# A change to a kernel

A Trainium2 kernel in raw Bass. Each change is traced through the code before it is run; then its result is given, and at the end why.

## The inputs

From the reference program:

~~~python
kernel_name = 'mk_decoder_preln_d2_seqx_r8_fa7af5'
~~~

The reference program's inputs, by name, type and shape:

~~~text
x: float32 [32, 64, 512]
ctx_4096: float32 [32, 64, 512]
mask_1x1xSxS2_ff0: float32 [1, 1, 64, 64]
mask_SxS2_bk0: bool [64, 64]
L0_attn_q_weight: float32 [512, 512]
L0_attn_q_scale: float32 [512]
L0_attn_k_weight: float32 [128, 512]
L0_attn_k_scale: float32 [128]
L0_attn_v_weight: float32 [128, 512]
L0_attn_v_scale: float32 [128]
L0_attn_o_weight: float32 [512, 512]
L0_attn_o_scale: float32 [512]
L0_xattn_Wq: float32 [4096, 512]
L0_xattn_Wk: float32 [1024, 512]
L0_xattn_Wv: float32 [1024, 512]
L0_xattn_Wo: float32 [512, 4096]
L0_xattn_q_norm_w: float32 [128]
L0_xattn_k_norm_w: float32 [128]
L0_ffn_c1_w: float32 [16, 512]
L0_ffn_c2_w: float32 [1792, 16]
L0_ffn_w1: float32 [1792, 512]
L0_ffn_w2t: float32 [1792, 512]
L1_attn_Wqkv: float32 [512, 544]
L1_attn_Wo: float32 [512, 512]
L1_xattn_w_q: float32 [512, 512]
L1_xattn_w_k: float32 [128, 512]
L1_xattn_w_v: float32 [128, 512]
L1_xattn_w_out: float32 [512, 512]
L1_ffn_weight: float32 [512, 512]
L1_ffn_lora_A: float32 [8, 512, 16]
L1_ffn_lora_B: float32 [8, 16, 512]
L1_ffn_gw1: float32 [32, 512]
L1_ffn_gb1: float32 [32]
L1_ffn_ln_gamma: float32 [32]
L1_ffn_ln_beta: float32 [32]
L1_ffn_gw2: float32 [8, 32]
L1_ffn_gb2: float32 [8]
~~~

## The kernel

This version passes the check below. Parts that the changes do not touch are left out, as marked.

~~~python
from contextlib import ExitStack
import numpy as np
import concourse.bass as bass
from concourse import mybir
F32 = mybir.dt.float32
F32R = mybir.dt.float32r
U8 = mybir.dt.uint8
ALU = mybir.AluOpType
ACT = mybir.ActivationFunctionType
AX_X = mybir.AxisListType.X
P = 128
D = 512
KC = D // P
TOK = 2048
TILES = TOK // P
ST = 4
STOK = ST * P
NST = TILES // ST
SEQ = 64
SB = STOK // SEQ
HD = 16
CH = P // HD
# ... lines 23 to 26 left out
        self.sem, self.base, self.per = sem, base, per
    def at(self, i, k):
        return i * self.per + (self.base + k)
    def before(self, i):
        return i * self.per + self.base
class Signals:
# ... lines 33 to 35 left out
    def get(self, name, per, passes, had=0):
        sig = Sig(self.sems[name], self.total[name] - had, per)
        self.total[name] += per * passes - had
        return sig
# ... lines 40 to 48 left out
    def sig(self, name, per=1, passes=NST, had=0):
        return self.signals.get(name, per, passes, had)
# ... lines 51 to 62 left out
        last = eng.matmul(out, a, b, start=(n == 0), stop=(n == len(steps) - 1))
    return last
def x_tile(X, i, t):
    at = i % NST if isinstance(i, int) else i
    return X[:, bass.ds((at * ST + t) * D, D)]
class LayerNorm:
    FIRST = {name: n + 1 for n, name in enumerate(
        ("stat0", "aggr0", "stat1", "aggr1", "inv0", "stat2", "aggr2", "inv1", "stat3", "aggr3", "inv2", "inv3"))}
    def __init__(self, mem, X, ident, eps, wrap=0, width=STOK, xn=None, by_tile=False, groups=NST, kept=None, had=False,
                 small=None):
# ... lines 73 to 93 left out
        self.turned = mem.sig("xn_turned", ST, groups, ST if had else 0)
# ... lines 95 to 136 left out
    def normed(self, eng, i, t):
        if t == 0:
            eng.wait_ge(self.stat.sem, self.stat.at(i, 2 * ST + 1))
            eng.wait_ge(self.turned.sem, self.turned.before(i))
# ... lines 141 to 146 left out
    def tensor_turn(self, eng, i, t, bank):
# ... lines 148 to 151 left out
        last.then_inc(self.turned.sem, 1)
# ... lines 153 to 156 left out
    def scalar_hi(self, eng, i, t, bank):
        eng.wait_ge(self.turned.sem, self.turned.at(i, t + 1))
        eng.activation(self._part(self.buffers(i)[0] if self.in_other else self.hi, t), bank[:, :].rearrange("p (k n) -> p k n", k=KC),
                       ACT.Copy).then_inc(self.hi_ready.sem, 1)
# ... lines 161 to 174 left out
def small_attention(nc, signals, kinds, X, consts, drams, prefix, early=None, out=None, lead=None):
    ident, eps, ones, headmask = consts["ident"], consts["eps"], consts["ones"], consts["headmask"]
    sign, pair = kinds == ("sign",), kinds == ("alibi", "cross")
    assert sign or pair
    NG = NST * len(kinds)
    kind = [kinds[i // NST] for i in range(NG)]
    NX = NG + (NST if pair else 0)
    NP = 2 * ST
    RING = 8
    LAG = 3
    PTS = 4
    LASTP = NP * NG
    plan = attention_plan(NG, pair)
    SLOTS = len(plan)
    with ExitStack() as ctx:
        mem = Memory(ctx, nc, prefix, signals)
# ... lines 191 to 205 left out
        qT = mem.sb("qT", [P, 2, KC, STOK])
        Kbd = mem.sb("Kbd", [P, 2, SB, 4, SEQ])
        vT = mem.sb("vT", [P, STOK])
        Vbd = mem.sb("Vbd", [P, 2, SB, 4, 2 * HD])
        T = mem.sb("T", [P, RING, CH, SEQ])
        mx = mem.sb("row_max", [P, 4, CH])
        rs = mem.sb("row_sum", [P, 2, 2 * CH])
        ri = mem.sb("row_inv", [P, 2, 2, CH])
        PT = mem.sb("PT", [P, PTS, 2, 2, P])
# ... lines 215 to 218 left out
        if sign:
# ... lines 220 to 232 left out
            EARLY = {2 * NP + n: n for n in range(3 * KC)}
        S = [mem.ps2(f"S{n}") for n in range(2)]
        G = [mem.ps(f"G{n}") for n in range(2)]
        TP = mem.ps("TP")
        O = mem.ps("O")
        n_small = 16 * (2 if sign else 4)
        small = mem.sig("small_landed", n_small, 1)
        w_landed = [mem.sig(f"weight_landed_{n}", 16, 1 if sign else 3, 16 if pair and n < 3 else 0) for n in range(4)]
        w_hi = mem.sig("weights_hi", 4 if sign else 27, 1, len(LEAD) if pair else 0)
        w_lo = mem.sig("weights_lo", 0 if sign else 25, 1, len(LEAD) if pair else 0)
# ... lines 243 to 253 left out
        PRE = 5 if sign else 2
        pre = mem.sig("prologue_vector", PRE, 1)
        pre_pool = mem.sig("prologue_pool", 7 if sign else 1, 1)
        def sig(name, per):
            return mem.sig(name, per, NG)
        k_done, kbd_ready = sig("k_product", 1), sig("kbd_ready", 1)
# ... lines 260 to 266 stand in the diff
        norm_ready = sig("probabilities", 2 * NP)
        max_ready = sig("row_max_ready", 2 * NP)
# ... lines 269 to 275 stand in the diff
        if pair:
            ctx_landed = mem.sig("ctx_landed", 32)
            cth_ready, ctl_ready = mem.sig("ctx_hi_ready", KC), mem.sig("ctx_lo_ready", KC)
        PK = lambda w: w[:, :, :]
        raws = [(rk, Wk), (rq, Wq), (rv, Wv), (ro, Wo)]
        if sign:
            pieces = {(0, name): (PK(raw), [PK(w[0])], n) for n, (name, (raw, w)) in enumerate(zip("kqvo", raws))}
            piece_order = [(0, name) for name in "kqvo"]
        else:
# ... lines 285 to 288 left out
            piece_order = [(0, name) for name in ("k", "q0", "q1", "q2", "q3", "v", "o0", "o1", "o2", "o3")]
            piece_order += [(1, name) for name in ("k", "q0", "v", "q1", "q2", "q3", "o0", "o1", "o2", "o3")]
            piece_order += [(2, name) for name in ("k", "q0", "v", "q1", "q2", "q3", "o")]
# ... lines 292 to 297 left out
        def weight_slots(s):
            found = [(1, name) for at, name in ((NP * 2 + 3, "k"), (NP * 2 + 4, "q0"), (NP * 2 + 5, "v"), (NP * 2 + 7, "q1"),
                                                (NP * 3 + 1, "q2"), (NP * 3 + 2, "q3"), (NP * 4 + 5, "o0"), (NP * 4 + 5, "o1"),
                                                (NP * 4 + 5, "o2"), (NP * 4 + 5, "o3")) if at == s]
            found += [(2, name) for at, name in ((NP * 6 + 3, "k"), (NP * 6 + 4, "q0"), (NP * 6 + 5, "v"), (NP * 6 + 6, "q1"),
# ... lines 303 to 343 left out
        def taken_early(s, part):
            if s >= SLOTS - 1 or s >= LASTP:
                return []
            rows = [item for item in filled(s, 1) if item[1][0] == "x"]
# ... lines 348 to 350 left out
            free = all(item in ys for item in filled(s, 0))
# ... lines 352 to 377 left out
        def _(eng):
# ... lines 379 to 399 left out
            else:
                for half in range(2):
                    eng.dma_start(table[half * SEQ:(half + 1) * SEQ, :, :, :, :], drams[0]["alibi"])\
                       .then_inc(small.sem, 16)
                    eng.dma_start(mraw[half * SEQ:(half + 1) * SEQ, :], drams[1]["mask"]).then_inc(small.sem, 16)
# ... lines 405 to 409 left out
                for i in range(NST, NG):
                    for half in range(2):
                        if i > NST or half > 0:
                            eng.wait_ge(cth_ready.sem, cth_ready.at(i - NST, 2 * half))
                            eng.wait_ge(ctl_ready.sem, ctl_ready.at(i - NST, 2 * half))
# ... lines 415 to 426 left out
        def _(eng):
            def keep(item):
# ... lines 429 to 440 left out
                elif name == "k":
                    eng.wait_ge(k_done.sem, k_done.at(i, 1))
                    for h in range(4):
                        m = headmask[:, h:h + 1]
                        last = eng.activation(Kbd[:, i % 2, :, h, :], bank[:, :].rearrange("p (b s) -> p b s", b=SB),
                                              ACT.Copy, scale=m)
                    last.then_inc(kbd_ready.sem, 1)
                elif name[0] == "q":
# ... lines 449 to 452 left out
                    eng.activation(qT[:, i % 2, c, :], bank[:, :], ACT.Copy,
                                   scale=qs[:, c:c + 1] if sign else HD ** -0.5).then_inc(q_ready.sem, 1)
                elif name == "vt":
                    eng.wait_ge(vt_done.sem, vt_done.at(i, 1))
                    eng.activation(vT[:, :], bank[:, :], ACT.Copy).then_inc(vt_ready.sem, 1)
                elif name == "vp":
# ... lines 459 to 461 left out
                    for e in range(2):
                        rows = slice(e * SEQ, (e + 1) * SEQ)
                        last = eng.activation(Vbd[rows, i % 2, :, :, e * HD:(e + 1) * HD],
                                              bank[rows, :].rearrange("p (b j d) -> p b j d", b=SB, j=4), ACT.Copy)
                    last.then_inc(v_ready.sem, 1)
            def exponent(u):
                eng.wait_ge(sub_ready.sem, sub_ready.at(0, u + 1))
                eng.activation(T[:, u % RING, :, :], T[:, u % RING, :, :], ACT.Exp).then_inc(exp_ready.sem, 1)
# ... lines 470 to 481 stand in the diff
                               scale=scp[:, KC + 1:KC + 2] if sign else 1.0).then_inc(oh_ready.sem, 1)
            def weight_hi(g, name):
                raw, w, n = pieces[g, name]
                eng.wait_ge(w_landed[n].sem, w_landed[n].at(g, 16))
                used = NST * g - 1
                if g > 0 and name == "k":
# ... lines 488 to 494 left out
                eng.activation(w[0], raw, ACT.Sign if sign else ACT.Copy).then_inc(w_hi.sem, 1)
# ... lines 496 to 499 left out
            def stage_context(i, k):
# ... lines 501 to 503 left out
                eng.activation(cth[:, k, :], craw[:, k % 2, :], ACT.Copy).then_inc(cth_ready.sem, 1)
# ... lines 505 to 530 left out
            for s in range(SLOTS):
# ... lines 532 to 551 left out
                if sign and s in EARLY:
                    n = EARLY[s]
                    eng.wait_ge(e_landed.sem, e_landed.at(0, 32 if n < 2 * KC else 48))
                    eng.activation(early_of[n][0], early_of[n][2], ACT.Copy).then_inc(e_hi.sem, 1)
# ... lines 556 to 565 left out
        def _(eng):
# ... lines 567 to 576 left out
            def shift(u):
                eng.wait_ge(max_ready.sem, max_ready.at(0, u + 1))
# ... lines 579 to 581 left out
            eng.memset(Vbd[:, :, :, :, :], 0.0).then_inc(pre_pool.sem, 1)
# ... lines 583 to 588 left out
            def add_chunks(n, dst, count):
                raw, _ = raws[n]
                eng.wait_ge(w_abs.sem, w_abs.at(0, n + 1))
                eng.tensor_tensor(dst, raw[:, 0, :], raw[:, 1, :], ALU.add).then_inc(pre_pool.sem, 1)
                eng.tensor_tensor(raw[:, 2, :], raw[:, 2, :], raw[:, 3, :], ALU.add).then_inc(pre_pool.sem, 1)
                eng.wait_ge(pre_pool.sem, pre_pool.at(0, count + 2))
                eng.tensor_tensor(dst, dst, raw[:, 2, :], ALU.add).then_inc(pre_pool.sem, 1)
            if sign:
# ... lines 597 to 599 left out
                def add_y(i, t):
                    eng.wait_ge(y_added.sem, y_added.at(i, 2 * t + 1))
                    xt = x_tile(X, i, t)
                    eng.tensor_tensor(xt, xt, ysc, ALU.add).then_inc(y_added.sem, 1)
# ... lines 604 to 618 left out
            else:
                for s in range(SLOTS):
                    if s < LASTP:
# ... lines 622 to 626 left out
                    if 0 < s < LASTP + 1:
# ... lines 628 to 634 left out
                    for i in range(NST, NG):
                        for k in stage_slots(i).get(s, ()):
                            stage_context(i, k)
                experts.pool_rest(eng)
        @block.vector
        def _(eng):
            count = [0]
            def step(ins):
                count[0] += 1
                ins.then_inc(pre.sem, 1)
# ... lines 645 to 674 stand in the diff
                eng.wait_ge(exp_ready.sem, exp_ready.at(0, 2 * s + 2))
                eng.reduce_sum(rs[:, s % 2, :], T[:, at:at + 2, :, :].rearrange("p u h s -> p (u h) s"), AX_X)\
                   .then_inc(summed.sem, 1)
                eng.wait_ge(summed.sem, summed.at(0, s + 1))
                if s >= 2:
                    eng.wait_ge(norm_ready.sem, norm_ready.at(0, 2 * s - 2))
                eng.reciprocal(ri[:, s % 2, :, :].rearrange("p u h -> p (u h)"), rs[:, s % 2, :])\
                   .then_inc(inv_ready.sem, 1)
            def low_o(n):
                t = n % ST
                eng.wait_ge(oh_ready.sem, oh_ready.at(0, n + 1))
                src = O[:, :].rearrange("p (c n) -> p c n", c=KC)
                if sign:
                    eng.scalar_tensor_tensor(ol[:, t % 2, :, :], src, scp[:, KC + 1:KC + 2],
                                             oh[:, t % 2, :, :].bitcast(F32), ALU.mult, ALU.subtract)\
                       .then_inc(ol_ready.sem, 1)
                else:
                    eng.tensor_tensor(ol[:, t % 2, :, :], src, oh[:, t % 2, :, :].bitcast(F32), ALU.subtract)\
                       .then_inc(ol_ready.sem, 1)
            def take(item):
# ... lines 695 to 708 left out
                elif name[0] == "y":
# ... lines 710 to 715 left out
                    else:
                        eng.tensor_tensor(xt, xt, bank[:, :], ALU.add).then_inc(y_added.sem, 1)
            def weight_sum(n, dst):
                raw, _ = raws[n]
                eng.wait_ge(w_abs.sem, w_abs.at(0, n + 1))
                eng.reduce_sum(dst[:, :], PK(raw).rearrange("p k n -> p n k"), AX_X).then_inc(w_sum.sem, 1)
# ... lines 722 to 802 left out
        def _(eng):
# ... lines 804 to 812 left out
            def make(item):
# ... lines 814 to 817 left out
                if item in had_by:
                    sig, count = freed(had_by[item])
                    eng.wait_ge(sig.sem, count)
                elif bank_no[item] >= len(G):
                    eng.wait_ge(s_read.sem, s_read.at(0, 2 * LASTP))
# ... lines 823 to 853 left out
                elif name == "vt":
# ... lines 855 to 859 left out
                elif name == "vp":
                    eng.wait_ge(vt_ready.sem, vt_ready.at(i, 1))
                    cols = ident[:, :].rearrange("p (j e d) -> p e j d", e=2, d=HD)
                    for b in range(SB):
                        for e in range(2):
                            last = eng.matmul(bank[e * SEQ:(e + 1) * SEQ, b * SEQ:(b + 1) * SEQ],
                                              vT[:, b * SEQ:(b + 1) * SEQ], cols[:, e, :, :], start=True, stop=True,
                                              tile_position=(0, e * SEQ))
                    last.then_inc(v_done.sem, 1)
                else:
                    t = int(name[1])
                    eng.wait_ge(oh_ready.sem, oh_ready.at(i, t + 1))
                    eng.wait_ge(ol_ready.sem, ol_ready.at(i, t + 1))
                    if i % NST == 0 and t == 0:
                        weights_ready(i, "o" if sign else "o3")
                    products(eng, bank[:, :], [((oh[:, t % 2, k, :], ol[:, t % 2, k, :]),
                                                part(Wo, lambda w: w[:, k, :])) for k in range(KC)])\
# ... lines 877 to 899 stand in the diff
                if u >= 1:
                    eng.wait_ge(pt_ready.sem, pt_ready.at(0, u))
# ... lines 902 to 923 stand in the diff
                eng.wait_ge(w_sum.sem, w_sum.at(0, 2))
                eng.wait_ge(pre_pool.sem, pre_pool.at(0, 4))
                for c in range(KC):
                    eng.matmul(O[:, c:c + 1], sum_q[:, c * P:(c + 1) * P], ones[:, 0:1], start=True, stop=True)
                eng.matmul(O[:, KC:KC + 1], sum_k[:, :], ones[:, 0:1], start=True, stop=True)
                eng.matmul(O[:, KC + 1:KC + 2], sum_v[:, :], ones[:, 0:1], start=True, stop=True)\
                    .then_inc(pre_pe.sem, 1)
            if sign:
                eng.wait_ge(constants.sem, constants.at(0, 32))
            for item in order[:len(first)]:
                make(item)
                if sign and item[1] == "q0":
                    sum_scales()
# ... lines 937 to 948 stand in the diff
                    make(item)
            def free(n):
                sig, count = freed(last_in[n])
                eng.wait_ge(sig.sem, count)
            if pair:
                experts.tensor_rest(eng, TP, O, banks, free, lambda: weights_ready(NG, "o"))
LEAD = ("k", "q0", "q1", "q2", "q3", "v")
def attention_plan(groups, experts):
    n = 2 * ST
    plan = []
    for i in range(groups + 1):
# ... lines 960 to 962 left out
        if i == 0:
            a[0], b[0] = [(0, "q2")], [(0, "q3")]
            a[1], b[1] = [(0, "vt")], [(j, "x0"), (j, "x1")]
            a[2], b[2] = [(0, "vp")], [(j, "x2"), (j, "x3")]
            a[3], b[3] = [(j, "k")], [(j, "q0")]
        elif j < groups:
# ... lines 969 to 977 stand in the diff
            for t in range(1, ST):
                if j < groups or experts:
                    a[2 * t - 1].append((i - 1, f"y{t}"))
                else:
                    b[2 * t - 2].append((i - 1, f"y{t}"))
        if j == groups and not experts:
            b[6].append((i, "y0"))
        if j == groups and experts:
            a[7] = [(i, "y0")]
# ... lines 987 to 991 left out
        at, y = n * groups, groups - 1
# ... lines 993 to 1014 left out
def sparse_ffn(nc, signals, X, consts, a, lead, nexts):
    NU = ST * NQ
    NORM = 6
    ROOMS = 3
    with ExitStack() as ctx:
        mem = Memory(ctx, nc, "ffn", signals)
# ... lines 1021 to 1032 left out
        I = [mem.ps(f"I{n}") for n in range(2)]
        H = [mem.ps(f"H{n}") for n in range(2)]
        TP = [mem.ps(f"TP{n}") for n in range(2)]
# ... lines 1036 to 1101 left out
        def _(eng):
            def high(n):
                r = n % ROOMS
                eng.wait_ge(landed[r].sem, landed[r].at(0, 16 * use(n)))
                eng.activation(pieces[n][2][0], raw(n), ACT.Copy).then_inc(w_hi.sem, 1)
            def keep_r(i):
                eng.wait_ge(r_done.sem, r_done.at(i, 1))
                eng.activation(rT[:, :], H[0][:, :], ACT.Copy).then_inc(r_ready.sem, 1)
            def next_high(name):
# ... lines 1111 to 1113 left out
                eng.activation(w[0], src, ACT.Copy).then_inc(next_hi.sem, 1)
# ... lines 1115 to 1120 left out
            def scalar_pass(i, more, fresh):
                for s in range(2, NU + 2):
# ... lines 1123 to 1135 left out
                    eng.activation(hh[:, u % 2, 0:n], TP[u % 2][:, 0:n], ACT.Copy).then_inc(hh_ready.sem, 1)
# ... lines 1137 to 1174 left out
        def _(eng):
# ... lines 1176 to 1179 left out
            def add_last_y(i, at):
                eng.wait_ge(o_done.sem, o_done.before(i))
                xt = x_tile(X, at, ST - 1)
                eng.tensor_tensor(xt, xt, Y[(ST - 1) % 2][:, :], ALU.add).then_inc(y_added.sem, 1)
            def vector_pass(i, more, fresh, before):
# ... lines 1185 to 1191 left out
                for s in range(NU + 3):
# ... lines 1193 to 1239 left out
                    if s - 8 == NQ * t and 0 <= t < ST - 1:
                        eng.wait_ge(o_done.sem, o_done.at(i, NQ * (t + 1)))
                        xt = x_tile(X, i, t)
                        eng.tensor_tensor(xt, xt, Y[t % 2][:, :], ALU.add).then_inc(y_added.sem, 1)
# ... lines 1244 to 1253 left out
        def second(eng, i, u, inside=None):
# ... lines 1255 to 1344 left out
class Experts:
# ... lines 1346 to 1351 left out
        self.tmp, self.rows, self.spread, self.tw = room["tmp"], room["rows"], room["spread"], room["weighted"]
        self.th, self.tl = room["hi"], room["lo"]
        at = {"landing": 0, "work": 0}
# ... lines 1355 to 1387 left out
        self.count = 0
# ... lines 1389 to 1416 left out
    def store(self, eng):
        rows = self.out.rearrange("(t p) d -> p t d", p=P)
# ... lines 1419 to 1426 left out
    def x_part(self, m, k, at=slice(0, STOK)):
# ... lines 1428 to 1467 left out
    def scalar_keep(self, eng, m, name, bank):
        if name == "ta":
            eng.wait_ge(self.a_done.sem, self.a_done.at(m, 1))
            eng.activation(self.tmp[:, m, :], bank[:, :], ACT.Copy, scale=1.0 / RANK).then_inc(self.a_kept.sem, 1)
        elif name == "ga":
# ... lines 1473 to 1475 left out
            eng.activation(self.rows[0:GW, m % 2, :], bank[0:GW, :], ACT.Copy).then_inc(self.r_kept.sem, 1)
        elif name == "gt":
            self.keep_hT(eng, 0, bank)
    def keep_hT(self, eng, b, bank):
# ... lines 1480 to 1483 left out
        eng.activation(self.hT[:, 0:n], bank[:, 0:n], ACT.Copy).then_inc(self.ht_kept.sem, 1)
# ... lines 1485 to 1494 left out
    def step(self, eng, ins):
        self.count += 1
        ins.then_inc(self.gch.sem, 1)
        eng.wait_ge(self.gch.sem, self.gch.at(0, self.count))
    def vector_take(self, eng, m, name, bank):
# ... lines 1500 to 1509 left out
        elif name[0] == "m":
# ... lines 1511 to 1513 left out
            eng.tensor_tensor(xt, xt, bank[:, :], ALU.add).then_inc(self.m_added.sem, 1)
# ... lines 1515 to 1680 left out
NG = 8
NH = 4
# ... lines 1683 to 1685 left out
def cross_attention(nc, signals, X, consts, a, early, room, lead):
    ident, eps = consts["ident"], consts["eps"]
    NU = 2
    ROWS = 2 * NH
# ... lines 1690 to 1692 left out
    QC = 32
# ... lines 1694 to 1698 left out
    with ExitStack() as ctx:
        mem = Memory(ctx, nc, "xat", signals)
        ch, cl, Wkv = early
        Wq, Wo, raw, raw_kv, PT, oh = (room[name] for name in ("Wq", "Wo", "raw", "raw_kv", "PT", "oh"))
        qT = mem.sb("qT", [P, NH, STOK])
# ... lines 1704 to 1706 left out
        T = mem.sb("T", [P, 2 * NU, ROWS, SEQ])
# ... lines 1708 to 1713 left out
        mx = mem.sb("row_max", [P, 2, ROWS])
# ... lines 1715 to 1722 left out
        G = [mem.ps(f"G{n}") for n in range(2)]
        S = [mem.ps(f"S{n}") for n in range(2)]
        TP = [mem.ps(f"TP{n}") for n in range(2)]
        OT = [mem.ps(f"OT{n}") for n in range(2)]
        Q = [TP[0], G[0], G[1], G[0]]
        O = [OT, G]
# ... lines 1729 to 1734 left out
        def sig(name, per):
            return mem.sig(name, per, PASSES)
# ... lines 1737 to 1750 left out
        q_done, q_ready = sig("q_product", 2 * NH), sig("q_ready", 2 * NH)
        ms_done, sq_ready = sig("sums_of_squares", 2 * NH), sig("squares_ready", 2 * NH)
        qrms_ready, rqt_done, rq_ready = sig("q_rms_ready", 2), sig("q_rms_turned", 2), sig("q_inv_rms", 2)
        U = 2 * NU
        s_done, s_read, biased = sig("scores", U), sig("scores_read", U), sig("biased", U)
        sub_ready, exp_ready = sig("shifted", U), sig("exponentials", U)
        inv_ready, norm_ready = sig("inverse_sums", U), sig("probabilities", U)
        t_done, pt_ready, pv_done = sig("probs_turned", U), sig("PT_ready", U), sig("values_product", U)
        oh_ready, ol_ready = sig("oT_hi_ready", 2 * U), sig("oT_lo_ready", 2 * U)
# ... lines 1760 to 1828 left out
        def _(eng):
# ... lines 1830 to 1838 left out
            def keep_kv(jp, m):
# ... lines 1840 to 1842 left out
                eng.activation(V[:, m, :], KB[m][:, 2 * P:], ACT.Copy).then_inc(v_ready.sem, 1)
# ... lines 1844 to 1855 left out
            def w1_high(n):
                eng.wait_ge(w1_landed[n % 3].sem, w1_landed[n % 3].at(0, 16 * (n // 3 + 1)))
                eng.wait_ge(q_done.sem, q_done.at(LAST, 2 * NH))
                eng.activation(w1_piece(n)[1][0], w1_piece(n)[0], ACT.Copy).then_inc(w1_hi.sem, 1)
# ... lines 1860 to 1862 left out
            for j in range(PASSES):
# ... lines 1864 to 1871 left out
                def exponent(n):
                    eng.wait_ge(sub_ready.sem, sub_ready.at(j, n + 1))
                    eng.activation(T[:, n, :, :], T[:, n, :, :], ACT.Exp).then_inc(exp_ready.sem, 1)
                def keep_PT(n):
                    eng.wait_ge(t_done.sem, t_done.at(j, n + 1))
                    bank = (TP if n < NU else S)[n % 2]
                    eng.activation(PT[:, n % 2, :, :], bank[:, :].rearrange("p (c n) -> p c n", c=4),
                                   ACT.Copy).then_inc(pt_ready.sem, 1)
                def keep_oT(n):
                    eng.wait_ge(pv_done.sem, pv_done.at(j, TURN[n]))
                    if n >= NU:
                        eng.wait_ge(y_done.sem, y_done.at(j, 2 * (TURN[n] - NU)))
                    for t in range(2):
                        eng.activation(o_part(oh, n, t), o_bank(n, t), ACT.Copy).then_inc(oh_ready.sem, 1)
                def project(st):
                    for h in range(NH):
# ... lines 1888 to 1892 left out
                        eng.activation(qT[:, h, :], Q[h][:, :], ACT.Copy).then_inc(q_ready.sem, 1)
# ... lines 1894 to 1926 left out
                eng.activation(Wo[0][:, :, :], raw[:, :, :], ACT.Copy).then_inc(wo_hi.sem, 1)
                if jp == PAIRS - 1:
                    keep_context(gg)
                if j == LAST:
                    eng.wait_ge(c_landed[0].sem, c_landed[0].at(0, 16))
                    eng.activation(C1[0], c1raw, ACT.Copy).then_inc(c_hi.sem, 1)
# ... lines 1933 to 1936 left out
                if gg == 0 and jp + 1 < PASSES // 2:
                    eng.wait_ge(wkv_landed.sem, wkv_landed.at(jp, 16))
                    eng.activation(Wkv[0][:, :, :], raw_kv[:, :, :], ACT.Copy).then_inc(wkv_hi.sem, 1)
# ... lines 1940 to 1947 left out
                if j == LAST - 1:
                    eng.wait_ge(c_landed[1].sem, c_landed[1].at(0, 16))
                    eng.wait_ge(kv_done.sem, kv_done.at(jp, KV))
                    eng.activation(C2, c2raw, ACT.Copy).then_inc(c_hi.sem, 1)
# ... lines 1952 to 1959 left out
        def _(eng):
# ... lines 1961 to 1967 left out
            for j in range(PASSES):
                jp, gg = divmod(j, 2)
                def bias(n):
                    eng.wait_ge(s_read.sem, s_read.at(j, n + 1))
# ... lines 1972 to 2007 left out
        def _(eng):
            def square_k(jp, m):
# ... lines 2010 to 2014 left out
                eng.reduce_sum(ksum[:, 2 * m:2 * m + 2], junk, AX_X).then_inc(k_summed.sem, 1)
# ... lines 2016 to 2032 left out
            for j in range(PASSES):
# ... lines 2034 to 2045 left out
                def take_scores(n):
                    st, u = divmod(n, NU)
                    eng.wait_ge(s_done.sem, s_done.at(j, n + 1))
                    eng.wait_ge(rq_ready.sem, rq_ready.at(j, st + 1))
                    scale = rq[:, st, u, :, :].rearrange("p h t -> p (h t)")
                    eng.tensor_tensor(T[:, n, :, :], S[u][:, :].rearrange("p (r s) -> p r s", s=SEQ),
                                      scale.unsqueeze(2).to_broadcast([P, ROWS, SEQ]), ALU.mult)\
                       .then_inc(s_read.sem, 1)
# ... lines 2054 to 2063 left out
                def low_oT(n):
                    for t in range(2):
                        eng.wait_ge(oh_ready.sem, oh_ready.at(j, 2 * TURN[n] - 1 + t))
                        eng.tensor_tensor(o_part(ol, n, t), o_bank(n, t), o_part(oh, n, t).bitcast(F32),
                                          ALU.subtract).then_inc(ol_ready.sem, 1)
                def add_y(m):
# ... lines 2070 to 2073 left out
                    eng.tensor_tensor(xt, xt, TP[m % 2][:, :], ALU.add).then_inc(y_added.sem, 1)
# ... lines 2075 to 2151 left out
        def _(eng):
# ... lines 2153 to 2173 left out
            for j in range(PASSES):
                hf, g = divmod(j, NG)
                jp, gg = divmod(j, 2)
                def head(st, h):
# ... lines 2178 to 2180 left out
                    elif h == 3:
                        eng.wait_ge(q_ready.sem, q_ready.at(j, st * NH + 2))
# ... lines 2183 to 2187 left out
                def q_squares(st, h):
# ... lines 2189 to 2191 left out
                    for t in range(ST):
                        last = eng.matmul(OT[1][t * QC:(t + 1) * QC, 0:P], sel[:, NH - 1 - h:NH - 1 - h + QC],
                                          sq[:, h, t * P:(t + 1) * P], start=(h == 0), stop=(h == NH - 1),
                                          tile_position=(0, t * QC))
# ... lines 2196 to 2201 left out
                def scores(n):
                    st, u = divmod(n, NU)
                    eng.wait_ge(q_ready.sem, q_ready.at(j, (st + 1) * NH))
                    if st == 0:
                        eng.wait_ge(s_read.sem, s_read.before(j))
                        eng.wait_ge(pt_ready.sem, pt_ready.before(j))
                        eng.wait_ge(kt_ready.sem, kt_ready.at(jp, 4))
                    else:
                        eng.wait_ge(s_read.sem, s_read.at(j, n - 1))
                    for t in range(2):
                        for h in range(NH):
                            for b in range(2):
                                tok = (2 * u + t) * P + b * SEQ
                                key = st * STOK + (2 * u + b) * P + t * SEQ
                                at = (h * 2 + t) * SEQ
                                last = eng.matmul(S[u][b * SEQ:(b + 1) * SEQ, at:at + SEQ],
                                                  qT[:, h, tok:tok + SEQ], kT[:, gg, key:key + SEQ],
                                                  start=True, stop=True)
                    last.then_inc(s_done.sem, 1)
                def turn_probs(n):
                    eng.wait_ge(norm_ready.sem, norm_ready.at(j, n + 1))
                    if n < NU:
                        eng.wait_ge(q_ready.sem, q_ready.at(j, NH + 1))
                        eng.wait_ge(sq_ready.sem, sq_ready.at(j, NH + 1))
                    else:
                        eng.wait_ge(s_read.sem, s_read.at(j, n + 1))
# ... lines 2228 to 2231 left out
                def values(n):
                    st, u = divmod(n, NU)
                    eng.wait_ge(pt_ready.sem, pt_ready.at(j, n + 1))
                    if n == 1:
                        eng.wait_ge(q_ready.sem, q_ready.at(j, 2 * NH))
                        eng.wait_ge(sq_ready.sem, sq_ready.at(j, 2 * NH))
                    elif n == 0:
                        eng.wait_ge(rq_ready.sem, rq_ready.at(j, 2))
                        eng.wait_ge(qrms_ready.sem, qrms_ready.at(j, 2))
                    else:
                        eng.wait_ge(ol_ready.sem, ol_ready.at(j, 2 * (TURN[n] - 2)))
                    for b in range(2):
                        at = slice(b * SEQ, (b + 1) * SEQ)
                        for t in range(2):
                            rows = slice(t * SEQ, (t + 1) * SEQ)
                            last = eng.matmul(
                                o_bank(n, t)[:, :, at], V[rows, (st * NU + u) * 2 + b, gg * P:(gg + 1) * P],
                                PT[rows, u, :, at], start=True, stop=True)
                    last.then_inc(pv_done.sem, 1)
                def output(m):
# ... lines 2252 to 2254 left out
                    eng.wait_ge(ol_ready.sem, ol_ready.at(j, n))
                    if m < 2:
                        eng.wait_ge(pt_ready.sem, pt_ready.at(j, m + 1))
# ... lines 2258 to 2268 left out
                eng.wait_ge(ol_ready.sem, ol_ready.before(j))
                if gg == 0:
                    eng.wait_ge(s_read.sem, s_read.before(j))
                    eng.wait_ge(pt_ready.sem, pt_ready.before(j))
# ... lines 2273 to 2310 left out
                eng.wait_ge(q_ready.sem, q_ready.at(j, NH))
# ... lines 2312 to 2331 left out
                for m in range(ST, 2 * ST):
                    output(m)
                    if j == LAST and m < ST + 2:
                        for t in (2 * (m - ST), 2 * (m - ST) + 1):
                            if t >= 2:
                                eng.wait_ge(nln.lo_ready.sem, nln.lo_ready.at(0, t - 1))
                            else:
                                eng.wait_ge(pt_ready.sem, pt_ready.at(j, U))
                            nln.tensor_turn(eng, 0, t, NB[t])
def more_arrays(v):
# ... lines 2342 to 2346 left out
    return {
# ... lines 2348 to 2354 left out
        "C_mask": v["mask_1x1xSxS2_ff0"].reshape(SEQ, SEQ),
        "w1T": lay(v["L0_ffn_w1"].T), "c1T": lay(in_quarters(c1.T).T), "c2T": in_quarters(v["L0_ffn_c2_w"].T),
# ... lines 2357 to 2359 left out
        "moe_W": lay(v["L1_ffn_weight"].T),
        "moe_A": lay(lora), "moe_gate": lay(v["L1_ffn_gw1"].T),
        "moe_B": v["L1_ffn_lora_B"].reshape(NE * RANK, D), "moe_gw2": on_diagonal(v["L1_ffn_gw2"].T),
# ... lines 2363 to 2365 left out
def in_quarters(x):
    out = np.zeros((4, P // 4, x.shape[1]), np.float32)
    out[:, :x.shape[0]] = x
    return out.reshape(P, x.shape[1])
def on_diagonal(x):
# ... lines 2371 to 2373 left out
    return out.reshape(ST * x.shape[0], ST * x.shape[1])
def lay(a):
    k, n = a.shape
    return np.ascontiguousarray(a.reshape(k // P, P, n).transpose(1, 0, 2))
def alibi_table():
    slopes = (2.0 ** (-2.0 ** (-(5 - 3)))) ** np.arange(1, 33, dtype=np.float64)
    slopes = slopes.astype(np.float32)
# ... lines 2381 to 2387 stand in the diff
SIGNALS = (
    "biased",
    "row_max_ready",
    "small_landed",
    "weight_landed_0",
    "weight_landed_1",
# ... lines 2394 to 2519 left out
def load_constants(nc, signals, X, consts, dram):
# ... lines 2521 to 2524 left out
    with nc.semaphore("constants_made") as made, nc.Block() as block:
# ... lines 2526 to 2531 left out
        def _(eng):
            eng.memset(consts["eps"][:, :], LN_EPS).then_inc(made, 1)
            eng.memset(consts["ones"][:, :], 1.0).then_inc(made, 1)
            begin(eng, 0)
            eng.wait_ge(made, 2)
# ... lines 2537 to 2545 left out
def decoder(nc, a, out):
    with ExitStack() as ctx:
# ... lines 2548 to 2550 left out
        X = sb("X", [P, TILES * D])
# ... lines 2552 to 2554 left out
        with ExitStack() as kept:
# ... lines 2556 to 2564 left out
            W, N, A = KC * D, KC * P, KC * QW
            landing, landing2 = shared("landing", W), shared("landing2", W + 2 * N)
            first = shared("rounded", 6 * W, F32R)
            with ExitStack() as kept3:
# ... lines 2569 to 2587 left out
                _, _, q0, q1, k0, k1, v0, v1, noh, nol = views(first, W, W, W, W, N, N, N, N, 2 * N, 2 * N)
                lead.update({"rq": by(ro), "rk": by(rk), "rv": by(rv), "Wq": [by(q0), by(q1)], "Wk": [by(k0), by(k1)],
                             "Wv": [by(v0), by(v1)], "oh": halves(noh), "ol": halves(nol)})
                q0, q1, o0, o1, oh = views(second, W, W, W, W, W)
                raw, PT = views(landing2, W, 2 * N)
# ... lines 2593 to 2634 left out
~~~

## The check

Each version is built for the chip and then run in the instruction-level simulator with its race detector on. The run must end, and the outputs must be finite and agree with the reference within bounds. A version can fail by a data race, a semaphore race, a deadlock, NaN or inf, wrong values, a read of memory that it has not written, or a refusal by the build. The simulator fills memory that was never written with NaN and refuses most reads of bytes that still belong to an earlier tile.

## Change 1, to the kernel above

~~~diff
--- before.py
+++ after.py
@@ -260,7 +260,9 @@
         q_done, q_ready = sig("q_product", KC), sig("q_ready", KC)
         vt_done, vt_ready = sig("vT_product", 1), sig("vT_ready", 1)
         v_done, v_ready = sig("v_turned", 1), sig("v_ready", 1)
-        s_done = sig("scores", NP)
+        s_done = mem.sig("scores", ST * NG + 1, 1)
+        def scores_made(s):
+            return s_done, s_done.at(0, s + 1 if s < 2 else 2 + s // 2)
         s_read = sig("scores_read", 0 if sign else 2 * NP)
         summed = sig("vector_chain", NP)
         inv_ready = sig("inverse_sums", NP)
@@ -269,7 +271,7 @@
         sub_ready = sig("shifted", 2 * NP)
         exp_ready = sig("exponentials", 2 * NP)
         t_done, pt_ready = sig("probs_turned", 2 * NP), sig("PT_ready", 2 * NP)
-        pv_done = sig("values_product", NP)
+        pv_done = sig("values_product", ST)
         oh_ready, ol_ready = sig("oT_hi_ready", ST), sig("oT_lo_ready", ST)
         y_done = sig("y_product", ST)
         y_added = sig("y_added", ST * (2 if sign else 1))
@@ -470,12 +472,12 @@
             def keep_PT(u):
                 eng.wait_ge(t_done.sem, t_done.at(0, u + 1))
                 if u >= PTS:
-                    eng.wait_ge(pv_done.sem, pv_done.at(0, (u - PTS) // 2 + 1))
-                eng.activation(PT[:, u % PTS, :, :, :], TP[:, :].rearrange("p (c g n) -> p c g n", c=2, g=2), ACT.Copy)\
+                    eng.wait_ge(pv_done.sem, pv_done.at(0, (u - PTS) // PTS + 1))
+                eng.activation(PT[:, u % PTS, :, :, :], TP[:, :].rearrange("p (g c n) -> p g c n", c=2, g=2), ACT.Copy)\
                    .then_inc(pt_ready.sem, 1)
             def keep_o(n):
                 i, t = divmod(n, ST)
-                eng.wait_ge(pv_done.sem, pv_done.at(0, 2 * n + 2))
+                eng.wait_ge(pv_done.sem, pv_done.at(0, n + 1))
                 if n >= 2:
                     eng.wait_ge(y_done.sem, y_done.at(0, n - 1))
                 eng.activation(oh[:, t % 2, :, :], O[:, :].rearrange("p (c n) -> p c n", c=KC), ACT.Copy,
@@ -645,30 +647,35 @@
                 eng.wait_ge(pre.sem, pre.at(0, count[0]))
             def scores_of(u):
                 s, r = divmod(u, 2)
-                return S[s % 2][:, r * D:(r + 1) * D].rearrange("p (h s) -> p h s", h=CH)
+                return S[r][:, :].rearrange("p (g a h s) -> p a g h s", g=2, a=2, s=SEQ)[:, s % 2]
+            def by_pair(x):
+                return x.rearrange("p (g h) s -> p g h s", g=2)
+            def over_keys(x):
+                return by_pair(x.unsqueeze(2).to_broadcast([P, CH, SEQ]))
             def take_scores(u):
                 s, r = divmod(u, 2)
-                eng.wait_ge(s_done.sem, s_done.at(0, s + 1))
+                made, count = scores_made(s)
+                eng.wait_ge(made.sem, count)
                 if u >= RING:
                     eng.wait_ge(t_done.sem, t_done.at(0, u - RING + 1))
                 extra = table[:, s % 2, r, :, :] if kind[s // NP] == "alibi" else mbias[:, :].unsqueeze(1).to_broadcast([P, CH, SEQ])
-                eng.tensor_tensor(T[:, u % RING, :, :], scores_of(u), extra, ALU.add).then_inc(s_read.sem, 1)
+                eng.tensor_tensor(by_pair(T[:, u % RING, :, :]), scores_of(u), by_pair(extra), ALU.add).then_inc(s_read.sem, 1)
             def find_max(u):
                 eng.wait_ge(s_read.sem, s_read.at(0, u + 1))
                 if u >= 4:
                     eng.wait_ge(sub_ready.sem, sub_ready.at(0, u - 3))
                 eng.reduce_max(mx[:, u % 4, :], T[:, u % RING, :, :], AX_X).then_inc(max_ready.sem, 1)
             def max_pair(s):
-                eng.wait_ge(s_done.sem, s_done.at(0, s + 1))
+                made, count = scores_made(s)
+                eng.wait_ge(made.sem, count)
                 for u in (2 * s, 2 * s + 1):
-                    eng.reduce_max(mx[:, u % 4, :], scores_of(u), AX_X).then_inc(max_ready.sem, 1)
+                    eng.reduce_max(mx[:, u % 4, :].rearrange("p (g h) -> p g h", g=2), scores_of(u), AX_X).then_inc(max_ready.sem, 1)
             def shift_pair(s):
                 for u in (2 * s, 2 * s + 1):
                     eng.wait_ge(max_ready.sem, max_ready.at(0, u + 1))
                     if u >= RING:
                         eng.wait_ge(t_done.sem, t_done.at(0, u - RING + 1))
-                    eng.tensor_tensor(T[:, u % RING, :, :], scores_of(u),
-                                      mx[:, u % 4, :].unsqueeze(2).to_broadcast([P, CH, SEQ]),
+                    eng.tensor_tensor(by_pair(T[:, u % RING, :, :]), scores_of(u), over_keys(mx[:, u % 4, :]),
                                       ALU.subtract).then_inc(sub_ready.sem, 1)
             def invert(s):
                 at = 2 * s % RING
@@ -877,23 +884,25 @@
                         .then_inc(y_done.sem, 1)
             def scores(s):
                 i, p = divmod(s, NP)
-                t, half = divmod(p, 2)
-                if p < 2:
-                    eng.wait_ge(q_ready.sem, q_ready.at(i, 2 * half + 2))
+                t = p // 2
+                chunks = {0: (0, 1), 1: (2, 3)}.get(s, range(KC))
+                if p == 0 or s == 1:
+                    eng.wait_ge(q_ready.sem, q_ready.at(i, chunks[-1] + 1))
                     eng.wait_ge(kbd_ready.sem, kbd_ready.at(i, 1))
-                if s >= 2:
+                if s >= 1:
                     free = sub_ready if sign else s_read
-                    eng.wait_ge(free.sem, free.at(0, 2 * (s - 2) + 2))
-                for cc in range(2):
+                    eng.wait_ge(free.sem, free.at(0, 2 * s))
+                for c in chunks:
                     for b in range(2):
-                        for r in range(2):
-                            rows = slice(r * SEQ, (r + 1) * SEQ)
+                        for q in range(4):
+                            r, g = divmod(q, 2)
+                            rows = slice(q * 2 * HD, (q + 1) * 2 * HD)
                             tok = t * P + b * SEQ
-                            at = r * D + cc * 4 * SEQ
-                            last = eng.matmul(S[s % 2][b * SEQ:(b + 1) * SEQ, at:at + 4 * SEQ],
-                                              qT[rows, i % 2, 2 * half + cc, tok:tok + SEQ],
-                                              Kbd[rows, i % 2, 2 * t + b, :, :], start=True, stop=True,
-                                              tile_position=(r * SEQ, b * SEQ))
+                            at = g * D + c * 2 * SEQ
+                            last = eng.matmul(S[r][b * SEQ:(b + 1) * SEQ, at:at + 2 * SEQ],
+                                              qT[rows, i % 2, c, tok:tok + SEQ],
+                                              Kbd[rows, i % 2, 2 * t + b, 2 * g:2 * g + 2, :], start=True, stop=True,
+                                              tile_position=(q * 2 * HD, b * SEQ))
                 last.then_inc(s_done.sem, 1)
             def turn(u):
                 eng.wait_ge(norm_ready.sem, norm_ready.at(0, u + 1))
@@ -902,22 +911,21 @@
                 for j in range(4):
                     last = eng.transpose(TP[:, j * P:(j + 1) * P], T[:, u % RING, 2 * j:2 * j + 2, :], ident[:, :])
                 last.then_inc(t_done.sem, 1)
-            def values(s):
-                i, p = divmod(s, NP)
-                t, half = divmod(p, 2)
-                eng.wait_ge(pt_ready.sem, pt_ready.at(0, 2 * s + 2))
-                if p == 0:
+            def values(n):
+                i, t = divmod(n, ST)
+                eng.wait_ge(pt_ready.sem, pt_ready.at(0, 4 * n + 4))
+                if t == 0:
                     eng.wait_ge(v_ready.sem, v_ready.at(i, 1))
-                if half == 0 and s >= 2:
-                    eng.wait_ge(ol_ready.sem, ol_ready.at(0, s // 2))
+                if n >= 1:
+                    eng.wait_ge(ol_ready.sem, ol_ready.at(0, n))
+                turned = PT[:, :, :, :, :].rearrange("p (a r) g c n -> p r g a c n", r=2)
                 for b in range(2):
                     for r in range(2):
                         for g in range(2):
                             pair = 2 * r + g
-                            out = O[pair * 2 * HD:(pair + 1) * 2 * HD, :].rearrange("p (c n) -> p c n", c=KC)
-                            last = eng.matmul(out[:, 2 * half:2 * half + 2, b * SEQ:(b + 1) * SEQ],
-                                              Vbd[:, i % 2, 2 * t + b, pair, :],
-                                              PT[:, (2 * s + r) % PTS, :, g, b * SEQ:(b + 1) * SEQ],
+                            out = O[pair * 2 * HD:(pair + 1) * 2 * HD, :].rearrange("p (a c n) -> p a c n", a=2, c=2)
+                            last = eng.matmul(out[:, :, :, b * SEQ:(b + 1) * SEQ], Vbd[:, i % 2, 2 * t + b, pair, :],
+                                              turned[:, r, g, :, :, b * SEQ:(b + 1) * SEQ],
                                               start=True, stop=True, tile_position=(0, pair * 2 * HD))
                 last.then_inc(pv_done.sem, 1)
             def sum_scales():
@@ -937,12 +945,14 @@
             for s in range(SLOTS):
                 if LAG <= s < LASTP + LAG:
                     turn(2 * (s - LAG))
-                if s < LASTP:
+                if s < LASTP and s % 2 == 0:
                     scores(s)
-                if LAG + 1 <= s < LASTP + LAG + 1:
-                    values(s - LAG - 1)
+                if LAG + 2 <= s < LASTP + LAG + 2 and s % 2 == 1:
+                    values((s - LAG - 2) // 2)
                 for item in filled(s, 0):
                     make(item)
+                if s == 1:
+                    scores(s)
                 if LAG <= s < LASTP + LAG:
                     turn(2 * (s - LAG) + 1)
                 for item in filled(s, 1):
@@ -969,9 +979,9 @@
             b[0], b[1] = [(j, "x0"), (j, "x1")], [(j, "x2"), (j, "x3")]
             b[2], b[3] = [(j, "k")], [(j, "q0")]
         if j < groups:
-            b[4], b[5], a[6], b[6], b[7] = [(j, "vt")], [(j, "q1")], [(j, "vp")], [(j, "q2")], [(j, "q3")]
+            b[4], b[5], a[6], b[6], a[7] = [(j, "vt")], [(j, "q1")], [(j, "vp")], [(j, "q2")], [(j, "q3")]
             if not late:
-                a[7] = [(i, "y0")]
+                b[7] = [(i, "y0")]
         if later and i < groups:
             a[0] = [(i - 1, "y0")]
         if i > 0:
@@ -2381,7 +2391,7 @@
     q, k = np.arange(SEQ)[:, None, None], np.arange(SEQ)[None, None, :]
     t = slopes[None, :, None] * (k - q).astype(np.float32)
     t = np.where(k <= q, t, np.float32(-1e30)).astype(np.float32)
-    t = t.reshape(SEQ, 2, 2, 2, 4, SEQ).transpose(0, 1, 3, 2, 4, 5)
+    t = t.reshape(SEQ, 2, 2, 2, 2, 2, SEQ).transpose(0, 1, 3, 4, 2, 5, 6)
     return np.ascontiguousarray(t.reshape(SEQ, 2, 2, CH, SEQ))
 def by_member(a):
     return a.reshape(-1, CH, KC, HD).transpose(0, 2, 1, 3).reshape(-1, D)
~~~

### Trace

1. The diff in order.
 - `s_done` becomes one pass of `ST * NG + 1` counts, with a helper `scores_made`.
 - `pv_done` goes from NP to ST per group.
 - `keep_PT` changes its `pv_done` wait and the view of TP from (c g n) to (g c n). `keep_o` changes its wait.
 - `scores_of`, `by_pair` and `over_keys` give new views of S, T, mx and the bias. `take_scores`, `max_pair` and `shift_pair` use them.
 - `scores` now writes both S tensors with four 32-row tiles, all chunks at once. Steps 0 and 1 are split.
 - `values` runs once per t over all four PT slots.
 - The tensor loop gets new conditions.
 - In the plan, q3 moves to `a[7]` and y0 to `b[7]`.
 - The alibi table gets another permutation.

2. Counts of `s_done`. `scores` is called for even s below LASTP = 8·NG, which is 4·NG calls, and once at s = 1. The total is 4·NG + 1, as declared. The waits run s=0→1, s=1→2, s=2→3, s=3→3, s=4→4. The increments come from scores(0)=1, scores(1)=2, scores(2)=3, scores(4)=4. The last step, s = 8·NG−1, waits for 2 + 4·NG − 1 = 4·NG + 1. All agree.

3. Which bank does each row tile write? q = 0..3 gives r,g = divmod(q,2), the output is `S[r]` and `at = g * D + c * 2 * SEQ`, with D = 512 fp32 = one bank. So tile q has its own bank: S0/0, S0/1, S1/0, S1/1. The Trainium skill's PSUM page says that different row tiles must not write one bank together, while different column tiles may. Here the b tiles are columns 0 and 64 of the same row tile, so no collision arises. The highest column is 512 + 3·128 + 128 = 1024, inside the pair of banks.

4. Operand legality. lhsT is `qT[rows, ..., tok:tok+SEQ]`, 32 × 64. rhs is `Kbd[rows, ..., 2*g:2*g+2, :]`, 32 × 128. The output is 64 × 128. `tile_position=(q*32, b*64)` matches the start partitions of operands and output, and all are among 0/32/64/96, as the TensorE page asks. Every matmul has start and stop, so cleared written-bits cost nothing: no later product accumulates there.

5. Does the 32-row slice lose heads? The old code used 64 rows with four masks h, so mask h selects 16 rows within each half. Rows q·32 with q = 2r+g hold heads 2g and 2g+1 of half r. Kbd's slots 2g and 2g+1 are exactly those. The other rows contributed zeros before.

6. Head order. A column is g·512 + c·128 + h2·64. The view "(g a h s)" has strides 512, 256, 64, 1, so with c = 2a+cc, h = 2cc+h2. `[:, s % 2]` picks a, the old half. T then holds index 4g + 2cc + h2. The table: head = 16·half + 8·cc + 4·r + 2·g + h2. The reshape axes are (half, cc, r, g, h2), and the transpose gives (half, r, g, cc, h2). `table[:, s%2, r]` therefore has index 4g+2cc+h2, equal to T. The `mbias` broadcast does not depend on head.

7. Vector operands. Each has at most three free dims (g, h, s) beside the partition, and one tensor input from PSUM. T, mx, table and mbias are in SBUF. `reduce_max` reduces s of [P,2,4,64] into [P,2,4]. Splitting a step-0 dim in `by_pair(extra)` is only a view. These fit the 3-D patterns that the skill gives for tensor_tensor.

8. Turn and PT. `turn` transposes pairs 2j, 2j+1, and j = 2g+cc, so TP is (g c n), as the new view states. PT slot u%4 for u = 4n+2a+r is 2a+r. `"p (a r) g c n -> p r g a c n"` takes it apart in that order. The rhs is [128, 2, 2, 64], the output is [32, a, c, 64] of O at column (2a+c)·128 + b·64, and Vbd's pair is 2r+g. All match the old placement.

9. PT reuse. keep_PT(4) waits for pv_done 1, which is values(0), reader of all four slots. keep_PT(7) also waits for 1, and keep_PT(8) for 2. Overwriting is covered. O: values(n) waits for `ol_ready` n, hence for low_o(n−1), which itself waits for keep_o(n−1). The reads of O are finished.

10. Slots of `values`. s = 5 gives n = 0, s = 7 gives 1, and the last odd s = LASTP+3 gives 4·NG−1. The old last call was in slot LASTP+3 too, so SLOTS suffices. The last turn it needs, turn(4n+3), is issued in slot 2n+4, one slot earlier.

11. Is there a cycle through keep_PT(4n+4)? In slot 2n+5 TensorE issues turn(4n+4), then values(n). values(n) needs pt_ready 4n+4, set by keep_PT(4n+3), whose own wait is values(n−1). It needs low_o(n−1) too. In the passing kernel keep_PT(4n+4) waited for the old values(2n), which also waited for `ol_ready` n, so keep_o(n−1) already stands ahead of it on ScalarE. No new cycle.

12. `scores` against readers. S is now single: scores(s) waits for `free.at(0, 2 * s)`, that is, every reader of steps up to s−1. Step 1 waits for 2, step 2 for 4, step 8 for 16. This covers both the overwrite and a bank conflict between Vector reads and PE writes. Could the wait be unmeetable? shift or take of u = 2s−1 needs t_done 2s−8, and turn(2s−6) has been issued already. Their scores, scores(s−2), or scores(1) for s=2, were issued earlier. The Vector loop's slot order is left out. A lag of one step there would matter, but no printed line shows one: Pool's `shift` stands in `if s < LASTP` of its own loop.

13. q readiness. scores(0) waits for q_ready 2, and scores(1) for 4, after q2 and q3 in slot 0. scores(8) waits for `q_ready.at(1, 4)`. q3 of group 1 is now made in a[7], before slot 8. ScalarE's keep of slot-0 q3 already had to precede anything needing scores(1), so the same loop keeps slot 7's q3 in time.

14. The plan swap. Banks alternate vp, q2, q3, y0 instead of vp, q2, y0, q3. No other printed line writes `a[7]` when j < groups, and the experts' `a[7]` is for j == groups. y0 in b[7] needs values(n) of slot 5, earlier in the queue.

15. Buffers double by i % 2. k(i) is made in slot 8(i−1)+3, after the last scores of i−2 in slot 8(i−1)−2. vp(i) is made in slot 8(i−1)+6, after the last values of i−2 in slot 8(i−1)+3. In-order matmuls with k_done and v_done cover both. Whether left-out lines wait on `s_done` or `pv_done` with old counts cannot be seen.

16. Weighing. No fault was found in layout, counts, banks or order. The riskiest new access is scores(s) overwriting both S tensors while Vector may still read them. `eng.wait_ge(free.sem, free.at(0, 2 * s))` closes it. What remains is the unseen Vector loop and unseen waits. The forecast is a pass.

Verdict before the run: it passes the check (chance of passing: 83 in 100).

### Result

The version passed the check. It also gave the right result on a Trainium2 chip.

## Why change 1 passed

A near version failed with a data race:

~~~text
PsumBankConflict: PSUM bank conflict (core 0): PE WRITE(gqa_S0) and the earlier DVE READ(gqa_S0) both use PSUM bank 0, partitions 0-31, and nothing orders them: the earlier instruction is DVE instruction #44 and engine PE is only synchronized with DVE instructions through #36.
Prior Instruction I-1035 : DVE TensorTensor wait:S[row_max_ready]>=2 out=[dt.float32@gqa_T_set:[[4096, 128], [1, 512]]] in=[dt.float32@gqa_S0_set:[[1024, 128], [512, 2], [1, 256]], dt.float32@gqa_row_max_set:[[32, 128], [1, 8], [0, 64]]] op=AluOpType.subtract  update:S[shifted]++1
[cut]
~~~

From that version to this one (the hunks that bear on the fault; 8 others are left out):

~~~diff
--- before.py
+++ after.py
@@ -881,12 +885,13 @@
             def scores(s):
                 i, p = divmod(s, NP)
-                t, half = divmod(p, 2)
-                if p < 2:
-                    eng.wait_ge(q_ready.sem, q_ready.at(i, 2 * half + 2))
+                t = p // 2
+                chunks = {0: (0, 1), 1: (2, 3)}.get(s, range(KC))
+                if p == 0 or s == 1:
+                    eng.wait_ge(q_ready.sem, q_ready.at(i, chunks[-1] + 1))
                     eng.wait_ge(kbd_ready.sem, kbd_ready.at(i, 1))
-                if s >= 2:
+                if s >= 1:
                     free = sub_ready if sign else s_read
-                    eng.wait_ge(free.sem, free.at(0, 2 * (s - 2) + 2))
-                for cc in range(2):
+                    eng.wait_ge(free.sem, free.at(0, 2 * s))
+                for c in chunks:
                     for b in range(2):
                         for q in range(4):
@@ -894,7 +899,7 @@
                             rows = slice(q * 2 * HD, (q + 1) * 2 * HD)
                             tok = t * P + b * SEQ
-                            at = g * D + (2 * half + cc) * 2 * SEQ
+                            at = g * D + c * 2 * SEQ
                             last = eng.matmul(S[r][b * SEQ:(b + 1) * SEQ, at:at + 2 * SEQ],
-                                              qT[rows, i % 2, 2 * half + cc, tok:tok + SEQ],
+                                              qT[rows, i % 2, c, tok:tok + SEQ],
                                               Kbd[rows, i % 2, 2 * t + b, 2 * g:2 * g + 2, :], start=True, stop=True,
                                               tile_position=(q * 2 * HD, b * SEQ))
~~~

Each score step now reads both S tensors: `scores_of` returns `S[r]`, no longer `S[s % 2]`. The step before is therefore still being read when TensorE wants to write the next one. The easiest break is a write of `S[r]` beside Vector's read of step s−1. The line that stops it is `eng.wait_ge(free.sem, free.at(0, 2 * s))` under `if s >= 1`: two reads per step make 2s the count at which all steps through s−1 are read.

The near version already wrote `S[r]` but kept `free.at(0, 2 * (s - 2) + 2)`, that is 2s−2, which frees only step s−2, and nothing at all for s = 1. Its columns `(2 * half + cc) * 2 * SEQ` put both halves in the same bank, so neighbouring steps touched disjoint columns there, yet the bank still conflicts. The message names PE's write of `gqa_S0` and Vector's subtract read of it, in bank 0, partitions 0-31, with nothing ordering them. Which step it was is not printed; a step and the one before it is likely.

The rule comes from the message and from the Trainium skill's PSUM page, where two engines on one bank and quadrant collide even at disjoint columns. The old wait was right in the passing kernel because `S[s % 2]` alternated two tensors.

The trace in hindsight. Step 12 decided it: it found the wait for 2s and named it as what closes the S overwrite, and the near version's message bears that out.

Step 15 is false in "k(i) is made in slot 8(i−1)+3": beside i−2, i is at least 2, and `b[2], b[3] = [(j, "k")], [(j, "q0")]` gives 8(i−1)+2 if j is i+1, a line left out. Only group 1's k, in `a[3]`, stands at +3. The order still holds.

Step 12's placing of Pool's `shift`, step 13's ScalarE order, step 14's banks and step 5's head masks rest on left-out lines. The pass settles those doubts for this version, as it does step 15's about unseen waits with old counts.

To carry over. When a change makes every step use both PSUM tensors where steps had alternated between them, recount the wait before the write so that it covers the readers of the step just before, even at disjoint columns of a bank.
